# A change to a kernel

A Trainium2 kernel in raw Bass. Each change is traced through the code before it is run; then its result is given, and at the end why.

## The inputs

From the reference program:

~~~python
kernel_name = 'mk_decoder_postln_d1_seqx_r4_2cbf70'
~~~

The reference program's inputs, by name, type and shape:

~~~text
x: float32 [32, 256, 256]
ctx_1024: float32 [32, 77, 256]
L0_attn_time_decay: float32 [256]
L0_attn_time_first: float32 [256]
L0_attn_time_mix_k: float32 [1, 1, 256]
L0_attn_time_mix_v: float32 [1, 1, 256]
L0_attn_time_mix_r: float32 [1, 1, 256]
L0_attn_Wk: float32 [256, 256]
L0_attn_Wv: float32 [256, 256]
L0_attn_Wr: float32 [256, 256]
L0_attn_Wo: float32 [256, 256]
L0_xattn_Wq: float32 [256, 256]
L0_xattn_Wk: float32 [256, 256]
L0_xattn_Wv: float32 [256, 256]
L0_xattn_Wo: float32 [256, 256]
L0_xattn_q_norm_w: float32 [16]
L0_xattn_k_norm_w: float32 [16]
L0_ffn_w_gate: float32 [1024, 256]
L0_ffn_w_up: float32 [1024, 256]
L0_ffn_w_down: float32 [256, 1024]
~~~

## The kernel

This version passes the check below. Parts that the changes do not touch are left out, as marked.

~~~python
import math
from contextlib import ExitStack
import concourse.bass as bass
from concourse import mybir
BATCH, T, C = 32, 256, 256
S = 77
HEADS, DH = 16, 16
INNER = 1024
P = 128
J = T // P
G = C // P
HG = HEADS // G
FLAT = HG * S
NCH = -(-FLAT // P)
ROWS = [min(P, FLAT - P * n) for n in range(NCH)]
HEAD0 = [P * n // S for n in range(NCH)]
NHEAD = [(P * n + ROWS[n] - 1) // S - HEAD0[n] + 1 for n in range(NCH)]
VW = DH + 1
PAIRS = [((0, 0), (0, 1)), ((0, 2), (0, 3)), ((1, 0), (1, 1)), ((1, 2), (1, 3)), ((0, 4), (1, 4))]
NEG_INF = -1e38
PAIRS_A_LOOP = 2
MAGIC = 1.5 * 2.0 ** 23
E_MAX = 25.0
# ... lines 24 to 34 left out
def build(nc, x, xt, ctxt, vecs, wts, rope_q, rope_k, qnw, knw, wg, wu, wd, out):
    f32, bf16 = mybir.dt.float32, mybir.dt.bfloat16
    ALU, ACT, AX = mybir.AluOpType, mybir.ActivationFunctionType, mybir.AxisListType.X
    st = ExitStack()
    with st:
        def sb(name, shape, dt=f32):
            return st.enter_context(nc.sbuf_tensor(name, shape, dt))
        def sem(name):
            return st.enter_context(nc.semaphore(name))
        w_sb = sb("w_sb", [P, 8, G, C])
        WK, WV, WR, WO, XQ, XK, XV, XO = range(8)
        vec = sb("vec", [P, 5, G])
        wneg = sb("wneg", [P, G])
        ident = sb("ident", [P, P])
        identb = sb("identb", [P, P], bf16)
        ones = sb("ones", [P, P])
        half_pow = sb("half_pow", [P, J])
# ... lines 52 to 56 left out
        head_mask = sb("head_mask", [P, HG])
        neg_ind = sb("neg_ind", [P, G, FLAT], bf16)
        ones_blk = sb("ones_blk", [P, NCH, 3])
        ropeq = sb("ropeq", [P, 2, J, DH])
        ropek = sb("ropek", [S, 2, DH])
        nw = sb("nw", [P, 2, DH])
        nw_sw = sb("nw_sw", [P, 2, DH])
        qa_t = sb("qa_t", [P, J, HEADS, DH])
        qb_t = sb("qb_t", [P, J, HEADS, DH])
        ka_t = sb("ka_t", [S, HEADS, DH])
        kb_t = sb("kb_t", [S, HEADS, DH])
        wg_q = sb("wg_q", [P, G, INNER], bf16)
        wu_q = sb("wu_q", [P, G, INNER], bf16)
        wd_q = sb("wd_q", [P, INNER // P, C], bf16)
        wsum = sb("wsum", [P, 3])
        wmean = sb("wmean", [P, 3])
        winv = sb("winv", [P, 3])
        wd127 = sb("wd127", [P, 3])
# ... lines 75 to 77 left out
        x_tok = [sb(f"x_tok{i}", [P, J, C]) for i in range(2)]
        x_t = [sb(f"x_t{i}", [P, G, 1 + T]) for i in range(2)]
# ... lines 80 to 113 left out
        ctx_t = [sb(f"ctx_t{i}", [P, G, S]) for i in range(2)]
# ... lines 115 to 124 left out
        kb = sb("kb", [S, C])
        kab = sb("kab", [S, C])
        kr = sb("kr", [S, C])
# ... lines 128 to 130 left out
        v_blk = [sb(f"v_blk{i}", [P, G, NCH, 3 * VW]) for i in range(2)]
        x1_t = sb("x1_t", [P, G, T])
        qsq = sb("qsq", [P, J * C])
        q_sb = sb("q_sb", [P, J * C])
        qss = sb("qss", [P, J * HEADS])
        qms = sb("qms", [P, J * HEADS])
        qrs = sb("qrs", [P, J * HEADS])
        qln = sb("qln", [P, J * HEADS])
        qr0 = sb("qr0", [P, J * HEADS])
        qnt = [sb(f"qnt{i}", [P, J * HEADS]) for i in range(3)]
        qa = sb("qa", [P, J * C])
        qb = sb("qb", [P, J * C])
        qab = sb("qab", [P, J * C])
        qr = sb("qr", [P, J, C])
        q_t = [sb(f"q_t{i}", [P, G, T]) for i in range(2)]
        q_tb = [sb(f"q_tb{i}", [P, G, T], bf16) for i in range(2)]
        m_pad = sb("m_pad", [P, J, P], bf16)
        m_t = sb("m_t", [P, T], bf16)
        p_t = sb("p_t", [P, len(PAIRS), 2, T])
        rden = sb("rden", [P, J, HEADS])
        o_n = sb("o_n", [P, J, C])
# ... lines 152 to 158 left out
        x_int = sb("x_int", [P, J, C])
        xq_t = sb("xq_t", [P, G, T], bf16)
        gate_silu = sb("gate_silu", [P, 2, 512])
        hid = sb("hid", [P, J, INNER])
        hmax = sb("hmax", [P, J])
        hmax_up = sb("hmax_up", [P, J])
        hmax_clip = sb("hmax_clip", [P, J])
        hmax_rec = sb("hmax_rec", [P, J])
        hid_scale = sb("hid_scale", [P, J])
# ... lines 168 to 182 stand in the diff
        sums_ready = sem("sums_ready")
        x_loaded = [sem(f"x_loaded{i}") for i in range(2)]
        xt_loaded = [sem(f"xt_loaded{i}") for i in range(2)]
        ctx_loaded = [sem(f"ctx_loaded{i}") for i in range(2)]
        v_placed = [sem(f"v_placed{i}") for i in range(2)]
        stored = [sem(f"stored{i}") for i in range(2)]
# ... lines 189 to 210 left out
        veps_ready = [sem(f"veps_ready{i}") for i in range(3)]
# ... lines 212 to 264 left out
        def wait(eng, s, value):
            if not (isinstance(value, int) and value <= 0):
                eng.wait_ge(s, value)
        def lagged(m, p, lag):
            parity = (p - lag) % 2
# ... lines 270 to 281 stand in the diff
                    step(PAIRS_A_LOOP * n + i // 2, i % 2)
            for i in range(depth):
                step(LAST + i // 2, i % 2)
        block = st.enter_context(nc.Block())
        @block.sync
        def _(sp):
            x_v = x.rearrange("b (j p) c -> b p j c", p=P)
            xt_v = xt.rearrange("b (g p) t -> b p g t", p=P)
            ctx_v = ctxt.rearrange("b (g p) s -> b p g s", p=P)
            out_v = out.rearrange("b (j p) c -> b p j c", p=P)
            def load_x(b, p, m):
                if isinstance(b, int) and b < 2:
                    return
                wait(sp, x_ready[0], b - 1)
                sp.dma_start(x_t[p][:, :, 1:1 + T], xt_v[b]).then_inc(xt_loaded[p], 16)
                sp.dma_start(x_tok[p][:, :, :], x_v[b]).then_inc(x_loaded[p], 16)
            def load_context(b, p, m):
                if isinstance(b, int) and b < 2:
                    return
                wait(sp, kv_ready, b - 1)
                sp.dma_start(ctx_t[p][:, :, :], ctx_v[b]).then_inc(ctx_loaded[p], 16)
            def place_values(b, p, m):
                wait(sp, kcopy_ready, 3 * b + 3)
                wait(sp, o_ready, 2 * b - 2)
                for r, h, n, q, k in V_PIECES:
                    c0 = (h - HEAD0[n]) * VW
                    sp.dma_start(v_blk[p][q:q + k, :, n, c0:c0 + DH],
                                 v_sb[p][r:r + k, :].rearrange("s (g h d) -> s g h d", g=G, d=DH)[:, :, h, :]
                                 ).then_inc(v_placed[p], 16)
# ... lines 311 to 403 stand in the diff
                pool.tensor_tensor(out=ms[:, :], in0=src[:, :], in1=rms_eps[0:ms.shape[0], 0:ms.shape[1]], op=ALU.add
                                   ).then_inc(ms_ready, 1)
            def rms_newton(ms, r0, nt, rs, ln_ready, nt_ready, rs_ready, prev, b):
                wait(pool, ln_ready, 2 * b + 2)
                pool.tensor_tensor(out=nt[0][:, :], in0=r0[:, :], in1=r0[:, :], op=ALU.mult).then_inc(nt_ready, 1)
                pool.wait_ge(nt_ready, 3 * b + 1)
                pool.tensor_tensor(out=nt[1][:, :], in0=nt[0][:, :], in1=ms[:, :], op=ALU.mult).then_inc(nt_ready, 1)
                pool.wait_ge(nt_ready, 3 * b + 2)
                pool.tensor_tensor(out=nt[2][:, :], in0=newton_a[0:ms.shape[0], 0:ms.shape[1]], in1=nt[1][:, :],
                                   op=ALU.subtract).then_inc(nt_ready, 1)
                pool.wait_ge(nt_ready, 3 * b + 3)
                wait(pool, *prev)
                pool.tensor_tensor(out=rs[:, :], in0=nt[2][:, :], in1=r0[:, :], op=ALU.mult).then_inc(rs_ready, 1)
            def ln_scale(i, b):
                wait(pool, var_ready[i], b + 1)
                pool.tensor_tensor(out=mneg[i][:, :], in0=zeros[:, :], in1=mv[i][:, :, 0], op=ALU.subtract)
                pool.tensor_tensor(out=veps[i][:, :], in0=mv[i][:, :, 1], in1=ln_eps[:, :], op=ALU.add
                                   ).then_inc(veps_ready[i], 1)
                wait(pool, veps_ready[i], b + 1)
                wait(pool, x_ready[i], b)
                pool.tensor_tensor(out=rstd[i][:, :], in0=veps[i][:, :], in1=half_pow[:, 0:J], op=ALU.pow
                                   ).then_inc(rstd_ready[i], 1)
                wait(pool, rstd_ready[i], b + 1)
                pool.tensor_tensor(out=nmean[i][:, :], in0=mneg[i][:, :], in1=rstd[i][:, :], op=ALU.mult
                                   ).then_inc(nmean_ready[i], 1)
            def halves(t, k):
                return t.rearrange("p (h d) -> p h d", d=DH)[:, :, 8 * k:8 * k + 8]
            def q_rope(b):
                wait(pool, qcopy_ready, 2 * b + 2)
                qbt = qb_t[:, :, :, :].rearrange("p j h d -> p (j h d)")
                pool.tensor_tensor(out=qa[:, :], in0=q_sb[:, :], in1=qa_t[:, :, :, :].rearrange("p j h d -> p (j h d)"),
                                   op=ALU.mult)
                for k in range(2):
                    last = pool.tensor_tensor(out=halves(qb[:, :], k), in0=halves(q_sb[:, :], 1 - k),
                                              in1=halves(qbt, k), op=ALU.mult)
# ... lines 439 to 441 left out
                pool.tensor_tensor(out=qab[:, :], in0=qa[:, :], in1=qb[:, :], op=ALU.add).then_inc(qrope_ready, 1)
            def k_rope(b):
                wait(pool, kcopy_ready, 3 * b + 3)
                kbt = kb_t[:, :, :].rearrange("p h d -> p (h d)")
                pool.tensor_tensor(out=ka[:, :], in0=k_sb[:, :], in1=ka_t[:, :, :].rearrange("p h d -> p (h d)"), op=ALU.mult)
# ... lines 447 to 451 left out
                pool.tensor_tensor(out=kab[:, :], in0=ka[:, :], in1=kb[:, :], op=ALU.add).then_inc(krope_ready, 1)
            def k_scale(b):
# ... lines 454 to 456 left out
                pool.tensor_tensor(out=kr[:, :].rearrange("p (h d) -> p h d", d=DH),
                                   in0=kab[:, :].rearrange("p (h d) -> p h d", d=DH),
                                   in1=krs[:, :, None].broadcast_to([S, HEADS, DH]), op=ALU.mult).then_inc(krope_ready, 1)
            def k_blocks(b, p):
                wait(pool, kts_ready, b + 1)
                wait(pool, st_ready, 5 * b - 5)
                for dst in (k_blkb[p], k_blk[p]):
                    last = pool.tensor_tensor(out=dst[:, :, :].rearrange("p g (h s) -> p g h s", h=HG),
                                              in0=kt[:, :, None, :].broadcast_to([P, G, HG, S]),
                                              in1=head_mask[:, None, :, None].broadcast_to([P, G, HG, S]),
                                              op=ALU.mult)
# ... lines 468 to 476 left out
            def rwkv_dx(b, p, m):
                pool.wait_ge(xt_loaded[p], 16 * m + 16)
                wait(pool, mix_ready, 3 * b)
                pool.tensor_tensor(out=dx[:, :, :], in0=x_t[p][:, :, 1:1 + T], in1=x_t[p][:, :, 0:T], op=ALU.subtract
                                   ).then_inc(dx_ready, 1)
            def rwkv_den(b):
# ... lines 483 to 485 left out
                pool.tensor_tensor(out=den_cur[:, :, :], in0=e_cur[:, :, :], in1=bb[:, :, 0:T], op=ALU.add).then_inc(den_ready, 1)
            def rwkv_num(b):
# ... lines 488 to 490 left out
                pool.tensor_tensor(out=num[:, :, :], in0=cur_v[:, :, :], in1=aa[:, :, 0:T], op=ALU.add).then_inc(num_ready, 1)
            def body(s):
# ... lines 493 to 498 left out
                if s[1]: rwkv_den(s[1][0])
                if s[2]: q_newton(s[2][0])
                if s[2]: k_mean(s[2][0])
                if s[2]: k_rope(s[2][0])
                if s[2]: k_newton(s[2][0])
# ... lines 504 to 510 stand in the diff
            act.wait_ge(vec_loaded, 16)
# ... lines 512 to 518 stand in the diff
                sc.preload_act_table_set(name)
            def x1_transposed(b):
                act.wait_ge(x1t_ready, b + 1)
                sc.activation(flat(x1_t[:, :, :]), pr[:, :], ACT.Copy).then_inc(x1ts_ready, 1)
            def x2_integers(b):
                act.wait_ge(xqt_ready, b + 1)
                sc.activation(flat(xq_t[:, :, :]), pt[:, :], ACT.Identity, bias=magic_n[:, 0:1]).then_inc(xqts_ready, 1)
# ... lines 526 to 536 left out
            def q_copies(b):
                act.wait_ge(q_ready, b + 1)
                wait(act, qss_ready, b)
                sc.activation(qsq[:, :], pk[:, :], ACT.Square, scale=DH ** -0.5).then_inc(qcopy_ready, 1)
                wait(act, qrope_ready, 2 * b)
                sc.activation(q_sb[:, :], pk[:, :], ACT.Copy).then_inc(qcopy_ready, 1)
            def q_transposed(b, p):
                act.wait_ge(qt_ready, b + 1)
                wait(act, st_ready, 5 * b - 5)
                sc.activation(flat(q_t[p][:, :, :]), pr[:, :], ACT.Copy).then_inc(qts_ready, 1)
                sc.activation(flat(q_tb[p][:, :, :]), pr[:, :], ACT.Copy).then_inc(qtb_ready, 1)
            def context_copies(b, p, m):
                act.wait_ge(kv_ready, b + 1)
                wait(act, krope_ready, 3 * b)
                sc.activation(ksq[:, :], pk[0:S, 0:C], ACT.Square, scale=DH ** -0.5).then_inc(kcopy_ready, 1)
                sc.activation(k_sb[:, :], pk[0:S, 0:C], ACT.Copy).then_inc(kcopy_ready, 1)
                wait(act, v_placed[p], 16 * len(V_PIECES) * m)
                sc.activation(v_sb[p][:, :], pk[0:S, C:2 * C], ACT.Copy).then_inc(kcopy_ready, 1)
            def keys_transposed(b):
                act.wait_ge(kt_ready, b + 1)
                wait(act, kblk_ready, b)
                sc.activation(flat(kt[:, :, :]), pr[:, 0:G * S], ACT.Copy).then_inc(kts_ready, 1)
# ... lines 559 to 561 left out
            def weight(b, n):
                dst, src, scale = ((e_new, d_new, 1.0), (e_old, d_old, -1.0), (e_cur, d_cur, 1.0), (e_r, rneg, 1.0))[n]
                act.wait_ge(d_ready[n], b + 1)
                wait(act, rw_ready, b)
                sc.activation(dst[:, :, :], src[:, :, :], ACT.Exp, scale=scale).then_inc(e_ready[n], 1)
            def reciprocal(b):
                act.wait_ge(den2_ready, b + 1)
                sc.activation(ln_den[:, :, :], den[:, :, :], ACT.Ln, scale=2.0 ** -LN_SHIFT).then_inc(ln_ready, 1)
                act.wait_ge(ln_ready, b + 1)
                sc.activation(rec_den[:, :, :], ln_den[:, :, :], ACT.Exp, scale=-1.0, bias=ln_bias[:, 0:1]).then_inc(rec0_ready, 1)
# ... lines 572 to 574 left out
            def numerators(b, q):
# ... lines 576 to 579 left out
                sc.activation(flat(p_t[0:k, q, :, :]), pb[q % 2][0:k, :], ACT.Exp).then_inc(pt_ready, 1)
# ... lines 581 to 608 left out
            def attention_transposed(b):
                act.wait_ge(ot_ready, b + 1)
                sc.activation(flat(o_t[:, :, :]), pb0[:, :], ACT.Copy).then_inc(ots_ready, 1)
            def body(s):
# ... lines 613 to 615 left out
                if s[1]: reciprocal(s[1][0])
# ... lines 617 to 638 left out
                if s[2]: maxima_transposed(s[2][0])
                if s[3]: gate(s[3][0], 2)
                if s[3]: gate(s[3][0], 3)
                tables("natural_log_exp_and_others")
                if s[2]: numerators(s[2][0], 0)
                if s[1]: power_q(s[1][0])
# ... lines 645 to 659 stand in the diff
                        last = nc.tensor.transpose(dst[:, g * T + j * P:g * T + (j + 1) * P],
                                                   src[:, j, g * P:(g + 1) * P], ident[:, :])
                last.then_inc(ready, 1)
            def project(dst, src, w, ready):
                for j in range(J):
                    for g in range(G):
                        last = mm(dst[:, j * C:(j + 1) * C], src[:, g, j * P:(j + 1) * P], w_sb[:, w, g, :],
                                  start=g == 0, stop=g == G - 1)
                last.then_inc(ready, 1)
            def rwkv_in(b, n):
                w, dst = ((WK, pk), (WR, pr), (WV, pv))[n]
# ... lines 671 to 677 left out
                for o in range(G):
                    for g in range(G):
                        last = mm(dst[:, o * T:(o + 1) * T], w_sb[:, w, g, o * P:(o + 1) * P], mix[:, n, g, :],
                                  start=g == 0, stop=g == G - 1)
                last.then_inc(kvr_ready[n], 1)
            def rwkv_out(b):
                pe.wait_ge(rw_ready, b + 1)
                project(pv, rw, WO, wo_ready)
# ... lines 686 to 689 left out
            def queries(b):
                pe.wait_ge(x1ts_ready, b + 1)
                wait(pe, z_ready, b + 2 if b_next(b) else 0)
                project(pk, x1_t, XQ, q_ready)
# ... lines 694 to 696 left out
            def keys_values(b, p, m):
                pe.wait_ge(ctx_loaded[p], 16 * m + 16)
                pe.wait_ge(qcopy_ready, 2 * b + 2)
                for n, w in enumerate((XK, XV)):
# ... lines 701 to 726 left out
            def shifted(b, p, q):
# ... lines 728 to 731 left out
                for s, (g, n) in enumerate(PAIRS[q]):
                    cols = slice(n * P, n * P + ROWS[n])
                    dst = pb[q % 2][0:ROWS[n], s * T:(s + 1) * T]
# ... lines 735 to 779 left out
            def down(b, j):
# ... lines 781 to 785 left out
                for n in range(INNER // P):
                    last = mm(pg[:, 0:C], hq_t[:, j, n, :], wd_q[:, n, :], start=n == 0, stop=n == INNER // P - 1)
# ... lines 788 to 790 left out
            def body(s):
# ... lines 792 to 820 left out
                if s[3]: shifted(s[3][0], s[3][1], 1)
                if s[0]: rwkv_in(s[0][0], 0)
                if s[3]: shifted(s[3][0], s[3][1], 2)
                if s[3]: shifted(s[3][0], s[3][1], 3)
                if s[3]: shifted(s[3][0], s[3][1], 4)
                if s[2]: q_transpose(s[2][0])
# ... lines 827 to 867 stand in the diff
            def rwkv_mix(b, p, n):
                dve.wait_ge(dx_ready, b + 1)
                wait(dve, kvr_ready[n], b)
                for g in range(G):
                    last = v.scalar_tensor_tensor(out=mix[:, n, g, :], in0=dx[:, g, :],
                                                  scalar=vec[:, (0, 2, 1)[n], g:g + 1],
                                                  in1=x_t[p][:, g, 0:T], op0=ALU.mult, op1=ALU.add)
                last.then_inc(mix_ready, 1)
            def rwkv_max(b):
                dve.wait_ge(kvr_ready[0], b + 1)
                for g in range(G):
                    last = v.tensor_tensor_scan(pp[:, g, 1:1 + T], wneg[:, g:g + 1].broadcast_to([P, T]),
                                                pk[:, g * T:(g + 1) * T], NEG_INF, ALU.add, ALU.max)
                last.then_inc(pp_ready, 1)
            def rwkv_z(b):
                dve.wait_ge(pp_ready, b + 1)
                v.tensor_tensor(out=z[:, :, :], in0=pk[:, :].rearrange("p (g t) -> p g t", g=G), in1=pp[:, :, 0:T],
                                op=ALU.subtract).then_inc(z_ready, 1)
            def rwkv_exponent(b, n):
                dst, c, op, lim = ((d_new, 3, ALU.min, 0.0), (d_old, 3, ALU.max, 0.0), (d_cur, 4, ALU.min, E_MAX))[n]
# ... lines 888 to 891 left out
                for g in range(G):
                    last = v.tensor_scalar(dst[:, g, :], z[:, g, :], vec[:, c, g:g + 1], lim, ALU.add, op)
                last.then_inc(d_ready[n], 1)
            def rwkv_r(b):
                dve.wait_ge(kvr_ready[1], b + 1)
                wait(dve, e_ready[3], b)
                v.tensor_scalar(rneg[:, :, :], pr[:, :].rearrange("p (g t) -> p g t", g=G), -1.0, R_MAX, ALU.mult, ALU.min
                                ).then_inc(d_ready[3], 1)
            def rwkv_v(b):
                dve.wait_ge(e_ready[0], b + 1)
                dve.wait_ge(kvr_ready[2], b + 1)
                v.tensor_tensor(out=ev[:, :, :], in0=e_new[:, :, :], in1=pv[:, :].rearrange("p (g t) -> p g t", g=G),
                                op=ALU.mult).then_inc(ev_ready, 1)
            def rwkv_current(b):
# ... lines 906 to 908 left out
                v.tensor_tensor(out=cur_v[:, :, :], in0=e_cur[:, :, :], in1=pv[:, :].rearrange("p (g t) -> p g t", g=G),
                                op=ALU.mult).then_inc(cur_ready, 1)
# ... lines 911 to 924 left out
            def rwkv_den2(b):
                dve.wait_ge(e_ready[3], b + 1)
                dve.wait_ge(den_ready, b + 1)
                v.scalar_tensor_tensor(out=den[:, :, :], in0=e_r[:, :, :], scalar=1.0, in1=den_cur[:, :, :],
                                       op0=ALU.add, op1=ALU.mult).then_inc(den2_ready, 1)
            def rwkv_newton(b, n):
                if n == 0:
                    dve.wait_ge(rec0_ready, b + 1)
                    v.tensor_tensor(out=newton_t[:, :, :], in0=den[:, :, :], in1=rec_den[:, :, :], op=ALU.mult).then_inc(newton_ready, 1)
                elif n == 1:
                    dve.wait_ge(newton_ready, 2 * b + 1)
                    v.scalar_tensor_tensor(out=rec_neg[:, :, :], in0=newton_t[:, :, :], scalar=2.0, in1=rec_den[:, :, :],
                                           op0=ALU.subtract, op1=ALU.mult).then_inc(newton_ready, 1)
                else:
# ... lines 939 to 941 left out
                    v.scalar_tensor_tensor(out=rw[:, :, :], in0=rec_neg[:, :, :], scalar=-1.0, in1=num[:, :, :],
                                           op0=ALU.mult, op1=ALU.mult).then_inc(rw_ready, 1)
            def ffn_quantise(b, p, n):
# ... lines 945 to 951 left out
                elif n == 2:
# ... lines 953 to 956 left out
                    v.reciprocal(amax_rec[:, :], amax_clip[:, :]).then_inc(amax_ready, 1)
                elif n == 3:
                    dve.wait_ge(amax_ready, 4 * b + 3)
                    v.tensor_scalar(x_scale[:, :], amax_rec[:, :], 127.0, None, ALU.mult).then_inc(amax_ready, 1)
# ... lines 961 to 977 left out
            def ffn_scale(b, n):
                if n == 0:
                    dve.wait_ge(hmax_ready, 2 * b + 2)
                    v.tensor_tensor(out=hmax_up[:, :], in0=hmax[:, :], in1=up_scale[:, :], op=ALU.mult).then_inc(hscale_ready, 1)
# ... lines 982 to 984 left out
                elif n == 2:
                    dve.wait_ge(hscale_ready, 4 * b + 2)
                    v.tensor_scalar(down_scale[:, :], hmax_clip[:, :], wd127[:, 2:3], None, ALU.mult)
                    v.reciprocal(hmax_rec[:, :], hmax_clip[:, :]).then_inc(hscale_ready, 1)
                else:
                    dve.wait_ge(hscale_ready, 4 * b + 3)
                    wait(dve, hu_ready, 2 * b)
                    v.scalar_tensor_tensor(out=hid_scale[:, :], in0=hmax_rec[:, :], scalar=127.0, in1=up_scale[:, :],
                                           op0=ALU.mult, op1=ALU.mult).then_inc(hscale_ready, 1)
            def ffn_residual(b, j, p):
                dve.wait_ge(down_ready, 2 * b + j + 1)
                wait(dve, x_ready[2], b)
                v.scalar_tensor_tensor(out=raw[2][:, j, :], in0=pg[:, 0:C], scalar=down_scale[:, j:j + 1], in1=x2[p][:, j, :],
                                       op0=ALU.mult, op1=ALU.add).then_inc(raw_ready[2], 1)
            def rwkv_residual(b, p, m):
                dve.wait_ge(wo_ready, b + 1)
                dve.wait_ge(x_loaded[p], 16 * m + 16)
                wait(dve, x_ready[0], b)
                v.tensor_tensor(out=raw[0][:, :, :].rearrange("p j c -> p (j c)"), in0=pv[:, :],
                                in1=x_tok[p][:, :, :].rearrange("p j c -> p (j c)"), op=ALU.add).then_inc(raw_ready[0], 1)
# ... lines 1005 to 1012 left out
            def q_scaled(b):
# ... lines 1014 to 1016 left out
                v.tensor_tensor(out=qr[:, :, :].rearrange("p j (h d) -> p (j h) d", d=DH),
                                in0=qab[:, :].rearrange("p (h d) -> p h d", d=DH),
                                in1=qrs[:, :, None].broadcast_to([P, J * HEADS, DH]), op=ALU.mult).then_inc(qr_ready, 1)
            def maxima(b, n):
# ... lines 1021 to 1023 left out
                v.tensor_reduce(out=m_pad[:, j, h0:h0 + 4],
                                in_=pb[1 - n % 2][:, 0:4 * S].rearrange("p (h s) -> p h s", s=S),
                                axis=AX, op=ALU.max).then_inc(max_ready, 1)
            def normalise(b, j):
                dve.wait_ge(o_ready, 2 * b + j + 1)
                o_v = pb[j][:, 0:HEADS * VW].rearrange("p (h w) -> p h w", w=VW)
                v.reciprocal(rden[:, j, :], o_v[:, :, DH]).then_inc(rden_ready, 1)
                dve.wait_ge(rden_ready, 2 * b + j + 1)
                v.tensor_tensor(out=o_n[:, j, :].rearrange("p (h d) -> p h d", d=DH), in0=o_v[:, :, 0:DH],
                                in1=rden[:, j, :, None].broadcast_to([P, HEADS, DH]), op=ALU.mult).then_inc(on_ready, 1)
            def attention_residual(b, p):
                dve.wait_ge(xo_ready, b + 1)
                wait(dve, x_ready[1], b)
                v.tensor_tensor(out=raw[1][:, :, :].rearrange("p j c -> p (j c)"), in0=pb1[:, :],
                                in1=x1[p][:, :, :].rearrange("p j c -> p (j c)"), op=ALU.add).then_inc(raw_ready[1], 1)
            def body(s):
# ... lines 1040 to 1085 left out
                if s[4]: ffn_hidden_max(s[4][0], 0)
                if s[5]: ln_aggregate(2, s[5][0])
                if s[2]: q_squares(s[2][0])
                if s[4]: ffn_gate(s[4][0], 2)
                if s[0]: rwkv_mix(s[0][0], s[0][1], 0)
                if s[2]: k_squares(s[2][0])
# ... lines 1092 to 1098 stand in the diff
    from concourse.bass_utils import run_bass_kernel_spmd
    a = {k: np.asarray(v) for k, v in inputs.items()}
    def rope(rows, theta, scale):
        freqs = theta ** (-np.arange(0, DH, 2, dtype=np.float32) / DH)
        ang = np.arange(rows, dtype=np.float32)[:, None] * freqs[None, :].astype(np.float32)
        cos, sin = np.cos(ang), np.sin(ang)
        return (np.stack([np.concatenate([cos, cos], 1), np.concatenate([-sin, sin], 1)]) * scale).astype(np.float32)
    xattn = [f"L0_xattn_{n}" for n in ("Wq", "Wk", "Wv", "Wo")]
    arrays = {
# ... lines 1108 to 1110 left out
        "vecs": np.ascontiguousarray(np.stack(
            [a[f"L0_attn_{n}"].reshape(G, P) for n in ("time_mix_k", "time_mix_v", "time_mix_r", "time_decay", "time_first")]
        ).transpose(2, 0, 1)),
        "wts": np.stack([np.ascontiguousarray(a[n].T) for n in
                         [f"L0_attn_{n}" for n in ("Wk", "Wv", "Wr", "Wo")] + xattn]),
        "rope_q": rope(T, 32.0, DH ** -0.5),
        "rope_k": rope(S, 1000.0, 1.0),
# ... lines 1118 to 1125 left out
    args.append(nc.dram_tensor("out", (BATCH, T, C), mybir.dt.float32, kind="ExternalOutput").ap())
# ... lines 1127 to 1129 left out
~~~

## The check

Each version is built for the chip and then run in the instruction-level simulator with its race detector on. The run must end, and the outputs must be finite and agree with the reference within bounds. A version can fail by a data race, a semaphore race, a deadlock, NaN or inf, wrong values, a read of memory that it has not written, or a refusal by the build. The simulator fills memory that was never written with NaN and refuses most reads of bytes that still belong to an earlier tile.

## Change 1, to the kernel above

~~~diff
--- before.py
+++ after.py
@@ -168,15 +168,19 @@
         down_scale = sb("down_scale", [P, J])
         hid_int = sb("hid_int", [P, J, INNER])
         hq_t = sb("hq_t", [P, 2, 8, P], bf16)
-        stage = hid[:, :, :].rearrange("p j n -> p (j n)")
-        stage2 = hid_int[:, :, :].rearrange("p j n -> p (j n)")
+        stages = [hid[:, :, :].rearrange("p j n -> p (j n)"), hid_int[:, :, :].rearrange("p j n -> p (j n)"),
+                  p_t[:, 0:4, :, :].rearrange("p q s t -> p (q s t)")]
         pk, pv, pr, pb0, pb1, pg, pu, pt = [st.enter_context(nc.psum_tensor(n, [P, 512], f32))
                                             for n in ("pk", "pv", "pr", "pb0", "pb1", "pg", "pu", "pt")]
         pb = [pb0, pb1]
         vec_loaded = sem("vec_loaded")
         w_loaded = sem("w_loaded")
-        stage_loaded = sem("stage_loaded")
+        rwkv_w_loaded = sem("rwkv_w_loaded")
+        rope_loaded = sem("rope_loaded")
+        stage_loaded = [sem(f"stage_loaded{i}") for i in range(3)]
         pool_setup = sem("pool_setup")
+        consts_ready = sem("consts_ready")
+        tables_ready = sem("tables_ready")
         dve_setup = sem("dve_setup")
         round_ready = sem("round_ready")
         act_setup = sem("act_setup")
@@ -270,12 +274,13 @@
             before = (p - lag - parity) // 2
             return 2 * m + (p - lag), parity, m + before
         LAST = BATCH // 2
-        def schedule(eng, body, depth):
+        def schedule(eng, body, depth, warm):
             def step(m, p):
                 body([lagged(m, p, lag) if not isinstance(m, int) or 0 <= 2 * m + p - lag < BATCH else None
                       for lag in range(depth + 1)])
             first = (depth + 2 + 2 * PAIRS_A_LOOP - 1) // (2 * PAIRS_A_LOOP) * PAIRS_A_LOOP
             for i in range(2 * first):
+                warm(i)
                 step(i // 2, i % 2)
             with eng.Fori(first // PAIRS_A_LOOP, LAST // PAIRS_A_LOOP) as n:
                 for i in range(2 * PAIRS_A_LOOP):
@@ -311,93 +316,111 @@
             def store(b, p, m):
                 wait(sp, x_ready[2], b + 1)
                 sp.dma_start(out_v[b], outb[p][:, :, :]).then_inc(stored[p], 16)
-            sp.dma_start(vec[:, :, :], vecs).then_inc(vec_loaded, 16)
-            for i in range(2):
+            def load_weight(n, ready):
+                sp.dma_start(w_sb[:, n, :, :], wts[n].rearrange("(g p) o -> p g o", p=P)).then_inc(ready, 16)
+            def load_inputs(i):
                 sp.dma_start(x_t[i][:, :, 1:1 + T], xt_v[i]).then_inc(xt_loaded[i], 16)
                 sp.dma_start(x_tok[i][:, :, :], x_v[i]).then_inc(x_loaded[i], 16)
                 sp.dma_start(ctx_t[i][:, :, :], ctx_v[i]).then_inc(ctx_loaded[i], 16)
-            for n in range(8):
-                sp.dma_start(w_sb[:, n, :, :], wts[n].rearrange("(g p) o -> p g o", p=P)).then_inc(w_loaded, 16)
-            sp.dma_start(ropeq[:, :, :, :], rope_q.rearrange("n (j p) d -> p n j d", p=P)).then_inc(w_loaded, 16)
-            sp.dma_start(ropek[:, :, :], rope_k.rearrange("n s d -> s n d")).then_inc(w_loaded, 16)
+            sp.dma_start(vec[:, :, :], vecs).then_inc(vec_loaded, 16)
+            sp.dma_start(x_t[0][:, :, 1:1 + T], xt_v[0]).then_inc(xt_loaded[0], 16)
+            for n in (WK, WR, WV):
+                load_weight(n, rwkv_w_loaded)
+            sp.dma_start(x_tok[0][:, :, :], x_v[0]).then_inc(x_loaded[0], 16)
+            sp.dma_start(ctx_t[0][:, :, :], ctx_v[0]).then_inc(ctx_loaded[0], 16)
+            for n in (WO, XQ, XK, XV, XO):
+                load_weight(n, w_loaded)
+            load_inputs(1)
+            sp.dma_start(ropeq[:, :, :, :], rope_q.rearrange("n (j p) d -> p n j d", p=P)).then_inc(rope_loaded, 16)
+            sp.dma_start(ropek[:, :, :], rope_k.rearrange("n s d -> s n d")).then_inc(rope_loaded, 16)
             for n, w in enumerate((qnw, knw)):
-                sp.dma_start(nw[:, n, :], w[None, :].broadcast_to([P, DH])).then_inc(w_loaded, 16)
+                sp.dma_start(nw[:, n, :], w[None, :].broadcast_to([P, DH])).then_inc(rope_loaded, 16)
                 for k in range(2):
                     sp.dma_start(nw_sw[:, n, 8 * k:8 * k + 8],
-                                 w[None, 8 - 8 * k:16 - 8 * k].broadcast_to([P, 8])).then_inc(w_loaded, 16)
+                                 w[None, 8 - 8 * k:16 - 8 * k].broadcast_to([P, 8])).then_inc(rope_loaded, 16)
             for n, (w, t) in enumerate(((wg, G), (wu, G), (wd, INNER // P))):
-                if n:
-                    sp.wait_ge(dve_setup, 4 * n)
-                sp.dma_start(hid[:, :, :].rearrange("p j n -> p (j n)").rearrange("p (t n) -> p t n", t=t),
-                             w.rearrange("(t p) n -> p t n", p=P)).then_inc(stage_loaded, 16)
-            sp.wait_ge(pool_setup, 4)
+                sp.dma_start(stages[n].rearrange("p (t n) -> p t n", t=t),
+                             w.rearrange("(t p) n -> p t n", p=P)).then_inc(stage_loaded[n], 16)
+            def warm(i):
+                if i == 2:
+                    sp.wait_ge(pool_setup, 4)
             def body(s):
                 if s[6]: store(*s[6])
                 if s[0]: load_x(*s[0])
                 if s[2]: place_values(*s[2])
                 if s[0]: load_context(*s[0])
-            schedule(sp, body, 6)
+            schedule(sp, body, 6, warm)
             for p in range(2):
                 sp.wait_ge(stored[p], 16 * LAST)
         @block.gpsimd
         def _(pool):
             for p in range(2):
-                pool.memset(v_blk[p][:, :, :, :], 0.0)
                 pool.memset(x_t[p][:, :, 0:1], 0.0)
-            pool.memset(ones_blk[:, :, :], 1.0)
             pool.memset(pp[:, :, 0:1], NEG_INF)
             pool.memset(aa[:, :, 0:1], 0.0)
             pool.memset(bb[:, :, 0:1], 0.0)
-            pool.memset(m_pad[:, :, :], 0.0)
-            pool.memset(ones[:, :], 1.0)
-            pool.memset(ident[:, :], 0.0)
-            pool.memset(identb[:, :], 0.0)
-            pool.memset(neg_ind[:, :, :], 0.0)
             pool.memset(magic_p[:, :], MAGIC)
             pool.memset(magic_n[:, :], -MAGIC)
             pool.memset(ln_bias[:, :], -LN_SHIFT * math.log(2.0))
-            pool.memset(head_mask[:, :], 1.0).then_inc(pool_setup, 1)
-            pool.wait_ge(pool_setup, 1)
-            pool.affine_select(out=head_mask[:, :], in_=head_mask[:, :], compare_op=ALU.is_ge, fill=0.0,
-                               base=0, pattern=[[-DH, HG]], channel_multiplier=1)
-            for n in range(NCH):
-                pool.affine_select(out=ones_blk[:, n, :], in_=ones_blk[:, n, :], compare_op=ALU.is_ge, fill=0.0,
-                                   base=P * n - S * HEAD0[n], pattern=[[-S, 3]], channel_multiplier=1)
-            for m in (ident, identb):
-                pool.affine_select(out=m[:, :], in_=m[:, :], compare_op=ALU.not_equal, fill=1.0,
-                                   base=0, pattern=[[-1, P]], channel_multiplier=1)
-            pool.affine_select(out=neg_ind[:, :, :].rearrange("p g (h s) -> p g h s", h=HG),
-                               in_=neg_ind[:, :, :].rearrange("p g (h s) -> p g h s", h=HG),
-                               compare_op=ALU.not_equal, fill=-1.0, base=0,
-                               pattern=[[-HG, G], [-1, HG], [0, S]], channel_multiplier=1).then_inc(pool_setup, 1)
-            pool.wait_ge(pool_setup, 2)
-            pool.affine_select(out=head_mask[:, :], in_=head_mask[:, :], compare_op=ALU.is_ge, fill=0.0,
-                               base=DH - 1, pattern=[[DH, HG]], channel_multiplier=-1)
-            for n in range(NCH):
-                pool.affine_select(out=ones_blk[:, n, :], in_=ones_blk[:, n, :], compare_op=ALU.is_ge, fill=0.0,
-                                   base=S * HEAD0[n] + S - 1 - P * n, pattern=[[S, 3]], channel_multiplier=-1)
             pool.memset(ln_eps[:, :], LN_EPS)
             pool.memset(zeros[:, :], 0.0)
             pool.memset(rms_eps[:, :], RMS_EPS)
             pool.memset(newton_a[:, :], 1.5 * 2.0 ** (1 / 3))
             pool.memset(newton_bias[:, :], -math.log(2.0) / 3)
-            pool.memset(half_pow[:, :], -0.5).then_inc(pool_setup, 1)
-            pool.wait_ge(pool_setup, 3)
-            for p in range(2):
-                for g in range(G):
-                    last = pool.tensor_copy(v_blk[p][:, g, :, :].rearrange("p n (l w) -> p n l w", w=VW)[:, :, :, DH],
-                                            ones_blk[:, :, :])
-            last.then_inc(pool_setup, 1)
-            pool.wait_ge(w_loaded, 16 * 16)
-            for j in range(J):
-                for h in range(HEADS):
-                    pool.tensor_tensor(out=qa_t[:, j, h, :], in0=ropeq[:, 0, j, :], in1=nw[:, 0, :], op=ALU.mult)
-                    pool.tensor_tensor(out=qb_t[:, j, h, :], in0=ropeq[:, 1, j, :], in1=nw_sw[:, 0, :], op=ALU.mult)
-            for h in range(HEADS):
-                pool.tensor_tensor(out=ka_t[:, h, :], in0=ropek[:, 0, :], in1=nw[0:S, 1, :], op=ALU.mult)
-                last = pool.tensor_tensor(out=kb_t[:, h, :], in0=ropek[:, 1, :], in1=nw_sw[0:S, 1, :], op=ALU.mult)
-            last.then_inc(pool_setup, 1)
-            pool.wait_ge(pool_setup, 5)
+            pool.memset(half_pow[:, :], -0.5).then_inc(consts_ready, 1)
+            pool.wait_ge(consts_ready, 1)
+            def matrices():
+                pool.memset(ones[:, :], 1.0)
+                pool.memset(ident[:, :], 0.0)
+                pool.memset(identb[:, :], 0.0)
+                for p in range(2):
+                    pool.memset(v_blk[p][:, :, :, :], 0.0)
+                pool.memset(ones_blk[:, :, :], 1.0)
+                pool.memset(m_pad[:, :, :], 0.0)
+                pool.memset(neg_ind[:, :, :], 0.0)
+                pool.memset(head_mask[:, :], 1.0).then_inc(pool_setup, 1)
+                pool.wait_ge(pool_setup, 1)
+                pool.affine_select(out=head_mask[:, :], in_=head_mask[:, :], compare_op=ALU.is_ge, fill=0.0,
+                                   base=0, pattern=[[-DH, HG]], channel_multiplier=1)
+                for n in range(NCH):
+                    pool.affine_select(out=ones_blk[:, n, :], in_=ones_blk[:, n, :], compare_op=ALU.is_ge, fill=0.0,
+                                       base=P * n - S * HEAD0[n], pattern=[[-S, 3]], channel_multiplier=1)
+                for m in (ident, identb):
+                    pool.affine_select(out=m[:, :], in_=m[:, :], compare_op=ALU.not_equal, fill=1.0,
+                                       base=0, pattern=[[-1, P]], channel_multiplier=1)
+                pool.affine_select(out=neg_ind[:, :, :].rearrange("p g (h s) -> p g h s", h=HG),
+                                   in_=neg_ind[:, :, :].rearrange("p g (h s) -> p g h s", h=HG),
+                                   compare_op=ALU.not_equal, fill=-1.0, base=0,
+                                   pattern=[[-HG, G], [-1, HG], [0, S]], channel_multiplier=1).then_inc(pool_setup, 1)
+                pool.wait_ge(pool_setup, 2)
+                pool.affine_select(out=head_mask[:, :], in_=head_mask[:, :], compare_op=ALU.is_ge, fill=0.0,
+                                   base=DH - 1, pattern=[[DH, HG]], channel_multiplier=-1)
+                for n in range(NCH):
+                    last = pool.affine_select(out=ones_blk[:, n, :], in_=ones_blk[:, n, :], compare_op=ALU.is_ge,
+                                              fill=0.0, base=S * HEAD0[n] + S - 1 - P * n, pattern=[[S, 3]],
+                                              channel_multiplier=-1)
+                last.then_inc(pool_setup, 1)
+                pool.wait_ge(pool_setup, 3)
+                for p in range(2):
+                    for g in range(G):
+                        last = pool.tensor_copy(v_blk[p][:, g, :, :].rearrange("p n (l w) -> p n l w", w=VW)[:, :, :, DH],
+                                                ones_blk[:, :, :])
+                last.then_inc(pool_setup, 1)
+            def rope_tables():
+                pool.wait_ge(rope_loaded, 16 * 8)
+                for j in range(J):
+                    for n, dst, w in ((0, qa_t, nw), (1, qb_t, nw_sw)):
+                        pool.tensor_tensor(out=dst[:, j, :, :], in0=ropeq[:, n, j, None, :].broadcast_to([P, HEADS, DH]),
+                                           in1=w[:, 0, None, :].broadcast_to([P, HEADS, DH]), op=ALU.mult)
+                for n, dst, w in ((0, ka_t, nw), (1, kb_t, nw_sw)):
+                    last = pool.tensor_tensor(out=dst[:, :, :], in0=ropek[:, n, None, :].broadcast_to([S, HEADS, DH]),
+                                              in1=w[0:S, 1, None, :].broadcast_to([S, HEADS, DH]), op=ALU.mult)
+                last.then_inc(tables_ready, 1)
+                pool.wait_ge(tables_ready, 1)
+            def warm(i):
+                if i == 1:
+                    matrices()
+                    rope_tables()
             def rms_mean(src, ms, src_ready, ms_ready, ln_ready, b):
                 wait(pool, src_ready, b + 1)
                 wait(pool, ln_ready, 2 * b)
@@ -504,7 +527,7 @@
                 if s[2]: k_scale(s[2][0])
                 if s[1]: rwkv_num(s[1][0])
                 if s[2]: k_blocks(s[2][0], s[2][1])
-            schedule(pool, body, 5)
+            schedule(pool, body, 5, warm)
         @block.scalar
         def _(act):
             sc = nc.scalar
@@ -512,7 +535,7 @@
             sc.activation(vec[:, 3, :], vec[:, 3, :], ACT.Exp).then_inc(act_setup, 1)
             act.wait_ge(act_setup, 1)
             sc.activation(wneg[:, :], vec[:, 3, :], ACT.Copy, scale=-1.0).then_inc(act_setup, 1)
-            act.wait_ge(pool_setup, 5)
+            act.wait_ge(consts_ready, 1)
             def flat(t):
                 return t.rearrange("p a b -> p (a b)")
             def tables(name):
@@ -645,15 +668,20 @@
                 if s[2]: numerators(s[2][0], 1)
                 if s[2]: numerators(s[2][0], 2)
                 if s[0]: weight(s[0][0], 3)
-            schedule(act, body, 5)
+            schedule(act, body, 5, lambda i: None)
         @block.tensor
         def _(pe):
             mm = nc.tensor.matmul
-            pe.wait_ge(pool_setup, 5)
-            for n in range(3):
-                pe.wait_ge(dve_setup, 1 + 4 * n)
-                mm(pt[:, n:n + 1], ones[:, :], wsum[:, n:n + 1], start=True, stop=True).then_inc(sums_ready, 1)
-            pe.wait_ge(dve_setup, 13)
+            pe.wait_ge(rwkv_w_loaded, 16 * 3)
+            def warm(i):
+                if i == 1:
+                    pe.wait_ge(pool_setup, 4)
+                    pe.wait_ge(w_loaded, 16 * 5)
+                if i == 2:
+                    pe.wait_ge(dve_setup, 1)
+                    mm(pt[:, 0:3], ones[:, :], wsum[:, :], start=True, stop=True).then_inc(sums_ready, 1)
+                if i == 4:
+                    pe.wait_ge(dve_setup, 6)
             def transposes(dst, src, ready):
                 for g in range(G):
                     for j in range(J):
@@ -827,41 +855,52 @@
                 if s[3]: attend(s[3][0], s[3][1], s[3][2], 0)
                 if s[3]: attend(s[3][0], s[3][1], s[3][2], 1)
                 if s[2]: keys_transpose(s[2][0])
-            schedule(pe, body, 5)
+            schedule(pe, body, 5, warm)
         @block.vector
         def _(dve):
             v = nc.vector
-            for n, dst in enumerate((wg_q, wu_q, wd_q)):
-                flat = dst[:, :, :].rearrange("p t n -> p (t n)")
-                dve.wait_ge(stage_loaded, 16 * n + 16)
-                v.tensor_reduce(out=wsum[:, n:n + 1], in_=stage, axis=AX, op=ALU.add,
-                                apply_absolute_value=True).then_inc(dve_setup, 1)
-                dve.wait_ge(sums_ready, n + 1)
-                v.tensor_scalar(wmean[:, n:n + 1], pt[:, n:n + 1], 1.0 / (C * INNER), 1e-5, ALU.mult, ALU.max
+            dve.wait_ge(act_setup, 2)
+            dve.wait_ge(consts_ready, 1)
+            def weight_sums():
+                for n in range(3):
+                    dve.wait_ge(stage_loaded[n], 16)
+                    last = v.tensor_reduce(out=wsum[:, n:n + 1], in_=stages[n], axis=AX, op=ALU.add,
+                                           apply_absolute_value=True)
+                last.then_inc(dve_setup, 1)
+            def weight_scales():
+                dve.wait_ge(sums_ready, 1)
+                v.tensor_scalar(wmean[:, :], pt[:, 0:3], 1.0 / (C * INNER), 1e-5, ALU.mult, ALU.max).then_inc(dve_setup, 1)
+                dve.wait_ge(dve_setup, 2)
+                v.tensor_scalar(wd127[:, :], wmean[:, :], 1.0 / 127.0, None, ALU.mult)
+                v.reciprocal(winv[:, :], wmean[:, :]).then_inc(dve_setup, 1)
+                dve.wait_ge(dve_setup, 3)
+            def weight_integers(n):
+                v.tensor_scalar(stages[n], stages[n], winv[:, n:n + 1], MAGIC, ALU.mult, ALU.add).then_inc(round_ready, 1)
+                dve.wait_ge(round_ready, 2 * n + 1)
+                v.tensor_scalar(stages[n], stages[n], MAGIC, 1.0, ALU.subtract, ALU.min).then_inc(round_ready, 1)
+                dve.wait_ge(round_ready, 2 * n + 2)
+                v.tensor_scalar((wg_q, wu_q, wd_q)[n][:, :, :].rearrange("p t n -> p (t n)"), stages[n], -1.0, None, ALU.max
                                 ).then_inc(dve_setup, 1)
-                dve.wait_ge(dve_setup, 4 * n + 2)
-                v.tensor_scalar(wd127[:, n:n + 1], wmean[:, n:n + 1], 1.0 / 127.0, None, ALU.mult)
-                v.reciprocal(winv[:, n:n + 1], wmean[:, n:n + 1]).then_inc(dve_setup, 1)
-                dve.wait_ge(dve_setup, 4 * n + 3)
-                v.tensor_scalar(stage2, stage, winv[:, n:n + 1], MAGIC, ALU.mult, ALU.add
-                                ).then_inc(dve_setup, 1)
-                dve.wait_ge(dve_setup, 4 * n + 4)
-                v.tensor_scalar(stage2, stage2, MAGIC, 1.0, ALU.subtract, ALU.min).then_inc(round_ready, 1)
-                dve.wait_ge(round_ready, n + 1)
-                last = v.tensor_scalar(flat, stage2, -1.0, None, ALU.max)
-            last.then_inc(dve_setup, 1)
-            dve.wait_ge(dve_setup, 13)
-            dve.wait_ge(act_setup, 2)
-            dve.wait_ge(pool_setup, 5)
+            def warm(i):
+                if i == 1:
+                    weight_sums()
+                if i == 2:
+                    weight_scales()
+                    weight_integers(2)
+                if i == 3:
+                    weight_integers(1)
+                    weight_integers(0)
+                if i == 4:
+                    dve.wait_ge(dve_setup, 6)
             def ln_stats(i, b):
+                wait(dve, veps_ready[i], b)
                 wait(dve, raw_ready[i], (2 * b + 2) if i == 2 else b + 1)
                 for j in range(J):
                     last = v.bn_stats(stats[i][:, j, :], raw[i][:, j, :])
                 last.then_inc(stats_ready[i], 1)
             def ln_aggregate(i, b):
-                dve.wait_ge(dve_setup, 13)
+                dve.wait_ge(consts_ready, 1)
                 dve.wait_ge(stats_ready[i], b + 1)
-                wait(dve, veps_ready[i], b)
                 for j in range(J):
                     last = v.bn_aggr(mv[i][:, j, :], stats[i][:, j, :])
                 last.then_inc(var_ready[i], 1)
@@ -1092,7 +1131,7 @@
                 if s[1]: rwkv_v(s[1][0])
                 if s[0]: rwkv_mix(s[0][0], s[0][1], 1)
                 if s[4]: ffn_gate(s[4][0], 3)
-            schedule(dve, body, 5)
+            schedule(dve, body, 5, warm)
 def kernel(**inputs):
     import numpy as np
     import concourse.bacc as bacc
~~~

### Trace

1. The diff, hunk by hunk.
 - Buffers: `stages` replaces `stage`/`stage2`: `hid`, `hid_int`, and `p_t[:, 0:4]`. New semaphores are `rwkv_w_loaded`, `rope_loaded`, `stage_loaded[0..2]`, `consts_ready`, `tables_ready`.
 - `schedule` gains `warm(i)`, called ahead of each peeled step.
 - SP: load order changes, weights split over two semaphores, three staging loads without waits, `pool_setup` wait at i = 2.
 - Pool: constants first with `consts_ready`; `matrices()` and `rope_tables()` at i = 1; rope tables by broadcast.
 - ACT: `consts_ready` replaces `pool_setup` 5.
 - PE: `rwkv_w_loaded` 48 up front; waits at i = 1 and 4; one matmul into `pt[:, 0:3]` at i = 2.
 - DVE: weight quantisation split over warm 1 to 4, through `dve_setup` and `round_ready`; in `ln_stats`/`ln_aggregate` the `veps_ready` wait moves.

2. Staging shapes. `hid` and `hid_int` are J × INNER = 2 × 1024 = 2048 fp32 per partition. `p_t[:, 0:4]` is 4 × 2 × 256 = 2048. `wg` and `wu` have t = 2, n = 1024; `wd` has t = 8, n = 256, so 2048 each. The slice is contiguous in the row. The shapes fit, and no SBUF tensor is added.

3. SP counts. WK, WR, WV give 3 × 16 = 48, matching `16 * 3`. WO, XQ, XK, XV, XO give 80, matching `16 * 5`. Rope: `ropeq`, `ropek`, then per n one `nw` and two `nw_sw`, so 2 + 6 = 8 DMAs and 128, matching `16 * 8`. All waits take full totals, which the Trainium skill's DMA page requires for landed data.

4. Who writes the constants before their first read? `x_t` column 0, `pp`, `aa`, `bb`, `magic_p`, `magic_n`, `ln_bias`, `ln_eps`, `zeros`, `rms_eps`, `newton_a`, `newton_bias` and `half_pow` all precede the increment of `consts_ready` on Pool. Pool, ACT and DVE each wait for 1. The GPSIMD page of the Trainium skill says each core takes its share in turn and completion joins all eight, so the last memset's completion covers the earlier ones.

5. `matrices()`. Increments of `pool_setup`: `head_mask` memset to 1, `neg_ind` select to 2, last `ones_blk` select to 3, last `v_blk` copy to 4. Pool waits 1, 2, 3 before each dependent operation. PE waits for 4 at i = 1, before it needs `ident`; step 0 has only lag 0 work, whose printed weight is `WK`. SP waits for 4 before step 2, where `place_values` for b = 0 first writes `v_blk`. DVE has no `pool_setup` wait, yet `maxima` writes `m_pad`: it reads score banks that PE fills only after its i = 1 wait, so the memset is ordered through PE. The six broadcast tensor operations have matching shapes, `[P, HEADS, DH]` or `[S, HEADS, DH]`, in SBUF only.

6. Does `p_t` as staging race with `numerators`? ACT writes `p_t` after `shifted` scores, which subtract maxima produced by DVE at lag 2 or later, hence after DVE's warm(2) has finished with `stages[2]`. The order would run through DVE, ACT and PE, provided DVE gets through warm(2).

7. PE and DVE across warm 1 and 2. DVE at i = 1 waits `stage_loaded[n]` ≥ 16 for n = 0, 1, 2; three reduces fill `wsum`, and the last brings `dve_setup` to 1. PE at i = 2 waits for 1, multiplies `ones` [P, P] with `wsum` [P, 3] into `pt[:, 0:3]`, and `sums_ready` becomes 1. DVE at i = 2 waits for that, writes `wmean` and `dve_setup` goes to 2, waits 2, then `wd127` and `winv`, `dve_setup` 3, waits 3. SP's loads precede every blocking wait, so nothing circular appears up to here.

8. The rounding. DVE's warm(2) then calls `weight_integers(2)`, while warm(3) calls 1 and 0. The question is whether the waited values follow the order of calls. The body is:
 `v.tensor_scalar(stages[n], ... winv ...).then_inc(round_ready, 1)`
 `dve.wait_ge(round_ready, 2 * n + 1)`
 `... .then_inc(round_ready, 1)`
 `dve.wait_ge(round_ready, 2 * n + 2)`
 The first call has n = 2. `round_ready` starts at 0 and becomes 1 after the first operation. The next instruction waits for 2 × 2 + 1 = 5.

9. Could something else bring it to 5? Within DVE's stream the missing increments are the second one of this call and those of calls 1 and 0, all behind the wait. In the old text the setup made exactly three increments, each followed by `round_ready, n + 1` for n = 0, 1, 2, which fits a semaphore owned by this block. No printed line on PE, ACT, Pool or SP increments it. The left-out lines cannot be checked, but nothing printed suggests a user. For n taken as 0, 1, 2 the formula would give 1..6; the calls run 2, 1, 0. DVE stays at the wait for 5 with the value at 1.

10. What follows on the others. `dve_setup` stays at 3, so PE could never pass `dve_setup` ≥ 6 at i = 4. Before that, DVE's step 2 body is never reached, so the mix, scan and residual increments of that step never come; PE, ACT, Pool and SP run out of work and block, and SP never sees `stored[p]` ≥ 16 × 16 = 256.

11. `ln_stats`. `wait(dve, veps_ready[i], b)` now sits ahead of the `bn_stats` of b. Pool reads `mv[i]` for b − 1 in `mneg` and then `veps`, whose increment covers both. `ln_aggregate` follows on DVE, so its write of `mv` remains protected. At b = 0 the wait is skipped. Whether every `ln_stats` of b stands after `ln_aggregate` of b − 1 lies in left-out body lines. The verdict does not need it.

12. The last buffers. `hid` and `hid_int` are meant to be finished in warm(3), ahead of lag 4 users; on PE the FFN of b = 0 is taken to begin in step 4, after its `dve_setup` 6 wait. The sum is 3 + 3 calls = 6, which agrees. No earlier unordered access shows.

13. Weighing. The wait for `round_ready` ≥ 5 with the value at 1 is met on every schedule, in the third peeled step, before any output is stored. No data race or unwritten read was found ahead of it. The expected result is a stop with DVE blocked and the other engines waiting on it.

Verdict before the run: it deadlocks (chance of passing: 2 in 100).

### Result

The version deadlocked.

~~~text
DeadlockException: Deadlock detected!
simulate(): machine quiescent with 43 timeline(s) still parked — deadlock:
  core 0 I-1593: parked on SemWait { wait: SyncWait { sync_type: semaphore, id: 145, ant_name: Some("den2_ready"), wait_mode: sem_ge_imm, wait_value: Some(1), wait_reg: None }, receive_overhead_ns: 8 }
  core 0 I-3052: parked on SemWait { wait: SyncWait { sync_type: semaphore, id: 149, ant_name: Some("rw_ready"), wait_mode: sem_ge_imm, wait_value: Some(1), wait_reg: None }, receive_overhead_ns: 29 }
  core 0 I-511: parked on SemWait { wait: SyncWait { sync_type: semaphore, id: 142, ant_name: Some("cur_ready"), wait_mode: sem_ge_imm, wait_value: Some(1), wait_reg: None }, receive_overhead_ns: 8 }
[cut]
~~~

## Trying a fix

Step 8 found it: DVE waits for `round_ready` 5 at value 1. The printed waits for `den2_ready`, `cur_ready` and `rw_ready` at 1 need DVE increments and are likely its followers; the cut hides DVE's own. Values must follow calls 2, 1, 0.

~~~diff
--- before.py
+++ after.py
@@ -877,7 +877,7 @@
             def weight_integers(n):
                 v.tensor_scalar(stages[n], stages[n], winv[:, n:n + 1], MAGIC, ALU.mult, ALU.add).then_inc(round_ready, 1)
-                dve.wait_ge(round_ready, 2 * n + 1)
+                dve.wait_ge(round_ready, 5 - 2 * n)
                 v.tensor_scalar(stages[n], stages[n], MAGIC, 1.0, ALU.subtract, ALU.min).then_inc(round_ready, 1)
-                dve.wait_ge(round_ready, 2 * n + 2)
+                dve.wait_ge(round_ready, 6 - 2 * n)
                 v.tensor_scalar((wg_q, wu_q, wd_q)[n][:, :, :].rearrange("p t n -> p (t n)"), stages[n], -1.0, None, ALU.max
                                 ).then_inc(dve_setup, 1)
~~~

Calls 2, 1, 0 now wait for 1 and 2, 3 and 4, 5 and 6, each the count its own increments give, and `dve_setup` reaches 6. The risk is a second fault: PE sends `sums_ready` only in its `warm(2)`. If its left-out step 1 holds `rwkv_out` for b = 0, which needs `rw_ready` from DVE's step 2, a cycle remains. The lag of that call is not printed, so the chance stays moderate. Chance of passing: 72 in 100.

The patched version passed the check.

The run confirms that the waits 1 to 6 in call order end the deadlock, and that the cycle feared in the forecast does not arise; that fear guessed at left-out lines. The patched version was not run on a chip. The patch cures the fault and gives up no overlap and no part of the change. It ties the formula to the call order 2, 1, 0; passing each call its position would serve as well.

## Why change 1 failed

The deciding rule comes from the code: a counting wait must not exceed the increments that can complete before it. In `weight_integers(n)` the index of the matrix stood for its place in time. Before the change the two coincided, since one loop ran n = 0, 1, 2 and waited for `n + 1` after one increment each. A chip would hang too, because DVE waits for increments queued behind its own wait.

The trace in hindsight. The verdict before the run was right. Steps 8 and 9 decided it, and they hold. The old setup made three increments of `round_ready`; the new one makes two in each of three calls.

Step 9 left open whether a left-out line increments `round_ready`. The patched version changes only the two wait values and passes, which agrees with there being none. Step 6 relied on unprinted lags for the maxima, step 5 on the unprinted place of `maxima`, and step 12 on the left-out placement of the FFN on PE. The doubt in step 11 about `ln_stats` lies in code that the patch leaves alone; its pass shows that the checker raised nothing there, and says nothing about the chip.

To carry over. When setup steps guarded by a running semaphore count are called in a new order, check that each wait value follows the call order and not the data index, starting with the first call against the value the semaphore holds then.
